# Shorter context prologue (10 blocks instead of 13), with layernorm moved earlier and the first half of the expert weight split brought into the first round

A Trainium2 kernel in raw Bass, reviewed for correctness before it was run.

## The reference

~~~python
import numpy as np
import jax
import jax.numpy as jnp
def _softmax(x, axis=-1):
    return jax.nn.softmax(x, axis=axis)
def _gelu(x):
    return jax.nn.gelu(x, approximate=True)
def _silu(x):
    return jax.nn.silu(x)
def _sigmoid(x):
    return jax.nn.sigmoid(x)
def _layernorm(x, axis=-1, eps=1e-05):
    m = jnp.mean(x, axis=axis, keepdims=True)
    v = jnp.var(x, axis=axis, keepdims=True)
    return (x - m) / jnp.sqrt(v + eps)
def _scatter_add(tgt, idx, src, axis=0):
    return tgt.at[idx].add(src)
def _segment_sum(src, seg, n):
    return jax.ops.segment_sum(src, seg, n)
kernel_name = 'mk_flamingo_gated_d1_seqx_r4_760823'
def setup_inputs(seed: int=0):
    np.random.seed(seed)
    _w = jnp.asarray
    def _rec_inputs():
        import jax
        import jax.numpy as jnp
        _rk = jax.random.key(seed)
        x = -0.0002928 + 1 * jax.random.normal(jax.random.fold_in(_rk, 1), (64, 256, 256), jnp.float32)
        _lenS = 256 - jax.random.randint(jax.random.fold_in(_rk, 7), (64,), 0, max(1, 256 // 4) + 1, jnp.int32)
        _lenS2 = 77 - jax.random.randint(jax.random.fold_in(_rk, 8), (64,), 0, max(1, 77 // 4) + 1, jnp.int32)
        _ctx_1024P = jax.random.normal(jax.random.fold_in(_rk, 11), (64, 16, 256), jnp.float32)
        _ctx_1024c = jax.random.dirichlet(jax.random.fold_in(_rk, 511), 0.3 * jnp.ones((16,), jnp.float32), (64, 77))
        _ctx_1024t = jnp.einsum('bsk,bkd->bsd', _ctx_1024c, _ctx_1024P)
        _ctx_1024t = _ctx_1024t * jax.lax.rsqrt(jnp.mean(jnp.square(_ctx_1024t)) + 1e-12) * 0.953939
        ctx_1024 = -1.39393e-06 + 0.999914 * (_ctx_1024t + 0.3 * jax.random.normal(jax.random.fold_in(_rk, 611), (64, 77, 256), jnp.float32))
        _g = jax.random.normal(jax.random.fold_in(_rk, 9001), (2, 1), jnp.float32)
        _g = jnp.sign(_g) * jnp.maximum(jnp.abs(_g), 1.0) + (_g == 0) * 1.0
        g_xattn = _g[0]
        g_ffn = _g[1]
        return (x, ctx_1024, g_xattn, g_ffn)
    x, ctx_1024, g_xattn, g_ffn = _rec_inputs()
    def _L0_xattn_setup():
        import jax, jax.numpy as jnp
        import numpy as np
        DIM = 256
        HEAD_DIM = 64
        NUM_HEADS = DIM // HEAD_DIM
        EPS = 1e-05
        def rms_norm(x, w):
            xf = x.astype(jnp.float32)
            n = xf * jax.lax.rsqrt(jnp.mean(xf * xf, axis=-1, keepdims=True) + EPS)
            return n.astype(x.dtype) * w.astype(x.dtype)
        key = jax.random.key(seed)
        ks = jax.random.split(key, 8)
        s = 1.0 / np.sqrt(DIM)
        return {'q_input': jax.random.normal(ks[0], (2, 512, DIM), dtype=jnp.float32), 'kv_input': jax.random.normal(ks[1], (2, 512, DIM), dtype=jnp.float32), 'Wq': jax.random.normal(ks[2], (DIM, DIM), dtype=jnp.float32) * s, 'Wkv': jax.random.normal(ks[3], (DIM, 2 * DIM), dtype=jnp.float32) * s, 'Wfc': jax.random.normal(ks[4], (DIM, DIM), dtype=jnp.float32) * s, 'fc_b': jnp.zeros((DIM,), dtype=jnp.float32), 'qn_w': jnp.ones((HEAD_DIM,), dtype=jnp.float32), 'kn_w': jnp.ones((HEAD_DIM,), dtype=jnp.float32)}
    _L0_xattn_all = _L0_xattn_setup()
    _L0_xattn_in = {k: v for k, v in _L0_xattn_all.items() if k in ('Wq', 'Wkv', 'Wfc', 'fc_b', 'qn_w', 'kn_w')}
    del _L0_xattn_all
    def _L0_ffn_setup():
        import jax, jax.numpy as jnp
        import numpy as np
        B, T, D, E, TOP_K = (4, 1024, 256, 8, 2)
        CAPACITY_FACTOR = 1.5
        key = jax.random.key(seed)
        k1, k2, k3 = jax.random.split(key, 3)
        x = jax.random.normal(k1, (B, T, D), dtype=jnp.float32)
        Wr = jax.random.normal(k2, (E, D), dtype=jnp.float32) * 0.02
        We = jax.random.normal(k3, (E, D, D), dtype=jnp.float32) * 0.02
        return {'x': x, 'Wr': Wr, 'We': We}
    _L0_ffn_all = _L0_ffn_setup()
    _L0_ffn_in = {k: v for k, v in _L0_ffn_all.items() if k in ('Wr', 'We')}
    del _L0_ffn_all
    return {'x': x, 'ctx_1024': ctx_1024, 'g_xattn': g_xattn, 'g_ffn': g_ffn, 'L0_xattn_Wq': _L0_xattn_in['Wq'], 'L0_xattn_Wkv': _L0_xattn_in['Wkv'], 'L0_xattn_Wfc': _L0_xattn_in['Wfc'], 'L0_xattn_fc_b': _L0_xattn_in['fc_b'], 'L0_xattn_qn_w': _L0_xattn_in['qn_w'], 'L0_xattn_kn_w': _L0_xattn_in['kn_w'], 'L0_ffn_Wr': _L0_ffn_in['Wr'], 'L0_ffn_We': _L0_ffn_in['We']}
def reference(x, ctx_1024, g_xattn, g_ffn, L0_xattn_Wq, L0_xattn_Wkv, L0_xattn_Wfc, L0_xattn_fc_b, L0_xattn_qn_w, L0_xattn_kn_w, L0_ffn_Wr, L0_ffn_We):
    import jax
    import jax.numpy as jnp
    def _L0_xattn_ref(q_input, kv_input, Wq, Wkv, Wfc, fc_b, qn_w, kn_w):
        import jax, jax.numpy as jnp
        import numpy as np
        DIM = 256
        HEAD_DIM = 64
        NUM_HEADS = DIM // HEAD_DIM
        EPS = 1e-05
        def rms_norm(x, w):
            xf = x.astype(jnp.float32)
            n = xf * jax.lax.rsqrt(jnp.mean(xf * xf, axis=-1, keepdims=True) + EPS)
            return n.astype(x.dtype) * w.astype(x.dtype)
        b, lq, _ = q_input.shape
        lk = kv_input.shape[1]
        q = (q_input @ Wq).reshape(b, lq, NUM_HEADS, HEAD_DIM)
        kv = kv_input @ Wkv
        k, v = jnp.split(kv, 2, axis=-1)
        k = k.reshape(b, lk, NUM_HEADS, HEAD_DIM)
        v = v.reshape(b, lk, NUM_HEADS, HEAD_DIM)
        q = rms_norm(q, qn_w)
        k = rms_norm(k, kn_w)
        scale = 1.0 / np.sqrt(HEAD_DIM)
        scores = jnp.einsum('bqhd,bkhd->bhqk', q, k) * scale
        attn = jax.nn.softmax(scores, axis=-1)
        x = jnp.einsum('bhqk,bkhd->bqhd', attn, v)
        x = x.reshape(b, lq, DIM)
        return x @ Wfc + fc_b
    def _L0_ffn_ref(x, Wr, We):
        import jax, jax.numpy as jnp
        import numpy as np
        B, T, D, E, TOP_K = (4, 1024, 256, 8, 2)
        CAPACITY_FACTOR = 1.5
        Bb, Tt, Dd = x.shape
        Ee = Wr.shape[0]
        K = TOP_K
        C = int(Tt * K / Ee * CAPACITY_FACTOR) + 1
        logits = jnp.einsum('btd,ed->bte', x, Wr)
        top_vals, top_idx = jax.lax.top_k(logits, K)
        w = jax.nn.softmax(top_vals, axis=-1)
        flat_e = top_idx.reshape(Bb, Tt * K)
        oh = jax.nn.one_hot(flat_e, Ee, dtype=jnp.int32)
        pos_all = jnp.cumsum(oh, axis=1) - oh
        pos = jnp.take_along_axis(pos_all, flat_e[..., None], axis=-1)[..., 0]
        keep = pos < C
        b_idx = jnp.arange(Bb, dtype=jnp.int32)[:, None]
        dst = (b_idx * Ee + flat_e) * C + pos
        dst = jnp.where(keep, dst, Bb * Ee * C).reshape(-1)
        x_rep = jnp.repeat(x, K, axis=1).reshape(-1, Dd)
        buf = jnp.zeros((Bb * Ee * C, Dd), dtype=x.dtype).at[dst].add(x_rep, mode='drop')
        expert_in = buf.reshape(Bb, Ee, C, Dd)
        expert_out = jnp.einsum('becd,edf->becf', expert_in, We)
        gathered = jnp.take(expert_out.reshape(Bb * Ee * C, Dd), dst, axis=0, mode='fill', fill_value=0.0)
        gathered = gathered.reshape(Bb, Tt, K, Dd)
        out = jnp.einsum('btk,btkd->btd', w, gathered)
        return out
    x = x + jnp.tanh(g_xattn[0]) * _L0_xattn_ref(_layernorm(x, axis=-1), ctx_1024, L0_xattn_Wq, L0_xattn_Wkv, L0_xattn_Wfc, L0_xattn_fc_b, L0_xattn_qn_w, L0_xattn_kn_w)
    x = x + jnp.tanh(g_ffn[0]) * _L0_ffn_ref(_layernorm(x, axis=-1), L0_ffn_Wr, L0_ffn_We)
    return x
_drawn_inputs = setup_inputs
def setup_inputs(seed=0):
    import zlib
    import numpy as np
    out = dict(_drawn_inputs(seed))
    spreads = {'L0_xattn_fc_b': (0.0, 0.1), 'L0_xattn_qn_w': (1.0, 0.2), 'L0_xattn_kn_w': (1.0, 0.2)}
    factors = {}
    for name, (base, spread) in spreads.items():
        noise = np.random.default_rng([zlib.crc32(name.encode()), seed]).standard_normal(out[name].shape)
        drawn = base * np.exp(spread * noise) if base else spread * noise
        out[name] = jnp.asarray(drawn.astype(out[name].dtype))
    for name, factor in factors.items():
        out[name] = (out[name] * factor).astype(out[name].dtype)
    return out
~~~

## The kernel before

This version passed the check below.

Parts that the change does not touch are left out, as marked.

~~~python
from contextlib import ExitStack
import concourse.bass as bass
from concourse import mybir
F32 = mybir.dt.float32
F32R = mybir.dt.float32r
BF16 = mybir.dt.bfloat16
ALU = mybir.AluOpType
ACT = mybir.ActivationFunctionType
AX = mybir.AxisListType
P = 128
B, LQ, D = 64, 256, 256
LK = 77
H, DH = 4, 64
E, TOPK = 8, 2
CAP = int(LQ * TOPK / E * 1.5) + 1
EPS = 1e-5
KC = D // P
BP = 2
PAIRS = B // BP
SUB = LQ // P
T = BP * SUB
TOK = T * P
HK = H * LK
PC = -(-HK // P)
CTX_ROWS = B * LK
BLOCKS = -(-CTX_ROWS // P)
LOAD = 4
V_HELD = 3
K_HELD = 3
CTX_HELD = 2 * LOAD
FILL_BLOCKS = 13
SPLIT_TERMS = ((0, 0), (0, 1), (1, 0))
BIG = 3.0e38
V_BLOCKS = ((0, 0), (1, 0), (1, 1), (2, 1))
def v_pieces():
    for h in range(H):
        row = h * LK
        while row < (h + 1) * LK:
            c = row // P
            end = min((h + 1) * LK, (c + 1) * P)
            yield V_BLOCKS.index((c, h // 2)), row - c * P, row - h * LK, end - row, h
            row = end
class Pair:
    def __init__(self, j, c):
        self.n = 2 * j + c
        self.half = j + c // 2
        self.parity = c % 2
class Signal:
    def __init__(self, sem, per_pair, unit=1):
        self.sem, self.per_pair, self.unit = sem, per_pair, unit
    def at(self, pair, k=None):
        return (pair.n * self.per_pair + (self.per_pair if k is None else k)) * self.unit
    def before(self, pair, back=1):
        n = pair.n - (back - 1)
        if isinstance(n, int):
            n = max(n, 0)
        return n * (self.per_pair * self.unit)
def build(nc, x, ctx_in, g_xattn, g_ffn, Wq, Wkv, Wfc, fc_b, qn_w, kn_w, Wr, We, out):
    es = ExitStack()
    with es:
        def sb(name, shape, dt=F32):
            return es.enter_context(nc.sbuf_tensor(name, shape, dt))
        def bank(name):
            return es.enter_context(nc.psum_tensor(name, [P, 512], F32))
        def sem(name):
            return es.enter_context(nc.semaphore(name))
# ... lines 67 to 71 left out
        kT_d = nc.dram_tensor("kT_rows", (P, KC, CTX_ROWS), F32, kind="Internal").ap()
        v_d = nc.dram_tensor("v_rows", (CTX_ROWS, 2, D), F32, kind="Internal").ap()
# ... lines 74 to 166 left out
        ROUTE_HALF, GAP_STEP, ROUTE_STEPS = 7, 9, 14
# ... lines 168 to 196 left out
        V_PIECES = list(v_pieces())
# ... lines 198 to 235 left out
        GATE_STEPS = 8
        gate_chain = sig("gate_chain", GATE_STEPS)
        pos_done = sig("pos_done", 1)
        CH = T * E // 2
# ... lines 240 to 255 left out
        FRONT_WEIGHTS = 4
        UNGATED = 2
        STAGE0_USERS = 3
        SLOTS = T * E // 2
# ... lines 260 to 263 left out
        def in_fill(c):
            return c < FILL_BLOCKS
        def cT_psum(c):
            bank = ((bkF, bkC)[c % 2] if in_fill(c) else bkE)
            return bank[:, 0:KC * P].rearrange("p (k r) -> p k r", k=KC)
        def kT_psum(c):
            bank = kv_bank(c) if in_fill(c) else bkE
            return bank[:, 0:KC * P].rearrange("p (m r) -> p m r", m=KC)
        def kv_bank_of(c):
            if not in_fill(c):
                return 0
            return 2 + c % 2 if c >= TWO_BANKS else c % 4
        def kv_bank(c):
            return kv_banks_in_fill[kv_bank_of(c)]
        def kv_bank_user_before(c):
            same = [b for b in range(c) if kv_bank_of(b) == kv_bank_of(c)]
            return same[-1] if same else None
        def ctx_rows_of(c):
            return ctx_sb[:, c % CTX_HELD] if in_fill(c) else ctx_late[:, c % 2]
        def block_of(f):
            c = FILL_BLOCKS - 1 + f.n
            return c if 1 <= f.n and c < BLOCKS else None
        def last_block(f):
            return ((f.n + 1) * BP * LK - 1) // P
        TWO_BANKS, SCORE_BLOCK = 8, 10
        HI_AT = {1: 1, 6: 2, 7: 3}
        LN1_STATS, LN1_SHIFT, LN1_ROWS = 1, 2, 2
        def p_chunks(t):
            return s_bank[t][:, 0:PC * P].rearrange("p (c q) -> p c q", c=PC)
        def o_half(b):
            return o_bank[b][:].rearrange("p (m q) -> p m q", m=KC)
        def front_bank(f, i):
            return (front_banks_in_fill if f.n == 1 else front_banks)[i]
        def qT_half(f, i):
            return front_bank(f, i)[:].rearrange("p (m c) -> p m c", m=KC)
        def product(out, pairs):
            terms = [(l[a], r[b]) for l, r in pairs for a, b in SPLIT_TERMS]
            for i, (l, r) in enumerate(terms):
                mm = nc.tensor.matmul(out, l, r, start=(i == 0), stop=(i == len(terms) - 1))
            return mm
        ZEROS, BIAS_G, SETUP_V = 3, 4, 5
        def tile_before_last(m, t):
            other = y_done[(t + 2) % T]
            return other.before(m) if t < 2 else other.at(m)
        LEAD = 2
        def chunk_of(k, m, p):
            c = k + LEAD
            return (m, c) if c < SLOTS else (p, c - SLOTS)
        def pipeline(engine, fill, step):
            def pair(n):
                return Pair(0, n) if n < PAIRS else None
            fill()
            for n in range(PAIRS):
# ... lines 317 to 319 left out
        def _(sp):
            def load(pair):
                for used in (xb_done, xn1_done):
                    sp.wait_ge(used.sem, used.before(pair, 2))
                    sp.sem_inc(waits_alone, 1)
                sp.dma_start(x_sb[:, pair.parity].rearrange("p (b s) d -> p b (s d)", b=BP),
                             x_v[pair.n]).then_inc(x_in[pair.parity], 16)
            def load_weights(ns):
                for n in ns:
                    view, src = weights[n][0:2]
                    if n == len(weights) - 1:
                        sp.wait_ge(stage_used, STAGE0_USERS)
                    if src.shape[-1] == E:
                        with nc.allow_non_contiguous_dma("router weights, once"):
                            for k in range(KC):
                                sp.dma_start(view[:, k], src[:, k]).then_inc(stage_in[n], 16)
                    else:
                        sp.dma_start(view, src).then_inc(stage_in[n], 16)
            def load_ctx(g):
                if g > 1:
                    sp.wait_ge(cT_ps, (g - 1) * LOAD)
                    sp.sem_inc(waits_alone, 1)
                n = min(LOAD, FILL_BLOCKS - g * LOAD)
                at = g * LOAD % CTX_HELD
                first_row = g * LOAD * P
                sp.dma_start(ctx_sb[:, at:at + n],
                             ctx_rows[first_row:first_row + n * P].rearrange("(j p) d -> p j d", p=P)
                             ).then_inc(ctx_in_sem[g % 2], 16)
            def load_late(c):
                sp.wait_ge(cT_ps, c - 1)
                sp.sem_inc(waits_alone, 1)
                rows = block_rows(c)
                sp.dma_start(ctx_late[0:rows, c % 2], ctx_rows[c * P:c * P + rows]).then_inc(ctx_late_in[c % 2], 16)
            load_weights([0])
            load_ctx(0)
            load(Pair(0, 0))
            with nc.allow_non_contiguous_dma("small one-time loads"):
                for dst, src in ((tanh_g[:, 0:1], g_xattn.partition_broadcast(P)),
                                 (tanh_g[:, 1:2], g_ffn.partition_broadcast(P)),
                                 (bias_bc[:], fc_b.partition_broadcast(P)),
                                 (qk_w[0:DH, 0:1], qn_w.rearrange("(d o) -> d o", o=1)),
                                 (qk_w[DH:P, 0:1], qn_w.rearrange("(d o) -> d o", o=1)),
                                 (qk_w[0:DH, 1:2], kn_w.rearrange("(d o) -> d o", o=1)),
                                 (qk_w[DH:P, 1:2], kn_w.rearrange("(d o) -> d o", o=1))):
                    sp.dma_start(dst, src).then_inc(w_in, 16)
            load_weights([1])
            load_ctx(1)
            load_weights(range(UNGATED, FRONT_WEIGHTS))
            load(Pair(0, 1))
            load_weights([FRONT_WEIGHTS])
            def store_v(c):
                rows, at = block_rows(c), c % V_HELD
# ... lines 372 to 394 left out
            def put_v(f):
                sp.wait_ge(o_ps.sem, o_ps.before(f))
                sp.sem_inc(waits_alone, 1)
                for block, row, k, n, h in V_PIECES:
                    for a in range(2):
                        sp.dma_start(vf[row:row + n, a * BP:(a + 1) * BP, block, (h % 2) * DH:(h % 2 + 1) * DH].bitcast(F32),
                                     v_of[f.n][k:k + n, a, :, h * DH:(h + 1) * DH]).then_inc(v_put.sem, 16)
            def store(pair, b):
                for t in range(b * SUB, (b + 1) * SUB):
                    sp.wait_ge(y_done[t].sem, y_done[t].at(pair))
                    sp.sem_inc(waits_alone, 1)
                sp.dma_start(out_v[pair.n][:, b], y[:, b * SUB:(b + 1) * SUB].rearrange("p s d -> p (s d)")
# ... lines 407 to 446 left out
        def _(pool):
# ... lines 448 to 460 left out
            def pow_m_half(dst, src, n, parts):
                return nc.gpsimd.tensor_tensor(dst, src, minus_half[0:parts, 0:n], ALU.pow)
            def ln1(f):
                pool.wait_ge(var1_done.sem, var1_done.at(f))
                pool.wait_ge(xn1_done.sem, xn1_done.before(f))
                pow_m_half(rstd1[:], ve1[:], T, P).then_inc(rstd1_done.sem, 1)
            def make_xb(f, t):
                pool.wait_ge(setup_v, BIAS_G)
                pool.wait_ge(x1_done.sem, x1_done.before(f))
                nc.gpsimd.tensor_tensor(xb[:, t], x_sb[:, f.parity, t], bias_g[:], ALU.add
                                        ).then_inc(xb_done.sem, 1)
            def ln2(p):
                pool.wait_ge(var2_done.sem, var2_done.at(p))
                pool.wait_ge(xn2_done.sem, xn2_done.before(p))
                pow_m_half(rstd2[:], ve2[:], T, P).then_inc(rstd2_done.sem, 1)
            def k_rsqrt(c):
                rows, at = block_rows(c), c % 2
                pool.wait_ge(k_ss_done, c + 1)
# ... lines 479 to 509 left out
            def slots(m, p, f):
                if f:
                    ln1(f)
                if m:
                    finish_tile(m, 0)
                if p:
                    ln2(p)
                if f and block_of(f):
                    k_rsqrt(block_of(f))
                if m:
                    finish_tile(m, 1)
# ... lines 521 to 523 left out
                    q_rsqrt(f, 1)
                    make_xb(f, 1)
                    make_xb(f, 3)
                    make_xb(f, 2)
                    normalise(f, 0)
                    normalise(f, 1)
                    normalise(f, 2)
                    normalise(f, 3)
                if m:
                    finish_tile(m, 2)
                    finish_tile(m, 3)
            def first_round(f, g):
                k_rsqrt(0)
                k_rsqrt(1)
                ln1(f)
                k_rsqrt(2)
                k_rsqrt(3)
                q_rsqrt(f, 0)
                k_rsqrt(4)
                q_rsqrt(f, 1)
                for c in range(5, SCORE_BLOCK):
                    k_rsqrt(c)
                ln1(g)
                for t in range(T):
                    if SCORE_BLOCK + t < FILL_BLOCKS:
                        k_rsqrt(SCORE_BLOCK + t)
                    normalise(f, t)
                for t in range(T):
                    make_xb(f, t)
            def second_round(p, f):
                ln2(p)
                q_rsqrt(f, 0)
                if block_of(f):
                    k_rsqrt(block_of(f))
                q_rsqrt(f, 1)
                for t in range(T):
                    make_xb(f, t)
                for t in range(T):
                    normalise(f, t)
            def fill():
                first_round(Pair(0, 0), Pair(0, 1))
                second_round(Pair(0, 0), Pair(0, 1))
            def step(m, p, f, ahead):
                slots(m, p, f)
            pipeline(pool, fill, step)
        @block.scalar
        def _(act):
            def gates():
                act.wait_ge(w_in, 16 * 7)
                nc.scalar.activation(tanh_g[:], tanh_g[:], ACT.Tanh).then_inc(tanh_ready, 1)
                act.wait_ge(tanh_ready, 1)
            def weights_hi(ns):
                for n in ns:
                    view, src, scale, w = weights[n]
                    act.wait_ge(stage_in[n], 16 * (KC if src.shape[-1] == E else 1))
                    if scale is None:
                        nc.scalar.activation(w[:, 0], view, ACT.Copy).then_inc(hi_ready, 1)
                    else:
                        nc.scalar.activation(w[:, 0], view, ACT.Copy, scale=scale).then_inc(hi_ready, 1)
            def copy(dst, src, **kw):
                return nc.scalar.activation(dst, src, ACT.Copy, **kw)
            def ln1(f):
                act.wait_ge(shift1_done.sem, shift1_done.at(f))
                act.wait_ge(xT_ps.sem, xT_ps.before(f))
                act.wait_ge(qT_ps.sem, qT_ps.before(f))
                for t in range(T):
                    nc.scalar.activation(xn1[:, t], x_sb[:, f.parity, t], ACT.Identity,
                                         scale=rstd1[:, t:t + 1], bias=shift1[:, t:t + 1]
                                         ).then_inc(xn1_done.sem, 1)
            def ln2(p):
                act.wait_ge(shift2_done.sem, shift2_done.at(p))
                act.wait_ge(x2T_ps.sem, x2T_ps.before(p))
# ... lines 596 to 612 left out
                nc.scalar.activation(k_sq[0:rows, c % 3], bank[:, 0:D], ACT.Square).then_inc(k_sq_done, 1)
                if c >= V_HELD:
                    act.wait_ge(v_stored[c % V_HELD], stored(c - V_HELD, V_HELD))
                copy(v_nat[0:rows, c % V_HELD, 0], bank[:, D:2 * D]).then_inc(v_hi, 1)
            def kT_part(c):
                rows = block_rows(c)
                act.wait_ge(kT_ps, c + 1)
                if c >= K_HELD:
                    act.wait_ge(kT_stored[c % K_HELD], stored(c - K_HELD, K_HELD))
                copy(kT_sb[:, c % K_HELD, :, 0:rows],
                     kT_psum(c)[:, :, 0:rows],
                     scale=qk_w[:, 2:3]).then_inc(kT_copied, 1)
            def contexts(blocks):
                for i in blocks:
                    if i + 1 < FILL_BLOCKS:
                        ctx_hi(i + 1)
                    if i == 2:
                        act.wait_ge(setup_v, SETUP_V)
                    if i >= 2:
                        kT_part(i - 2)
                    if i < FILL_BLOCKS:
                        kv(i)
                    if i in HI_AT:
                        weights_hi([HI_AT[i]])
            def xT_part(f, k):
                act.wait_ge(xT_ps.sem, xT_ps.at(f, k + 1))
                act.wait_ge(q_ps.sem, q_ps.before(f))
                copy(xT[:, 0, k], front_bank(f, k)[:]).then_inc(xT_hi.sem, 1)
            def q(f, i):
                act.wait_ge(q_ps.sem, q_ps.at(f, i + 1))
                act.wait_ge(q_ss_done.sem, q_ss_done.before(f))
                nc.scalar.activation(q_sq[:, i], front_bank(f, i)[:], ACT.Square).then_inc(q_sq_done.sem, 1)
                act.wait_ge(xT_ps.sem, xT_ps.at(f))
                copy(q_nat[:, 2 * i:2 * i + 2], front_bank(f, i)[:].rearrange("p (t d) -> p t d", d=D)
                     ).then_inc(q_nat_done.sem, 1)
            def q_part(f, i):
                act.wait_ge(qT_ps.sem, qT_ps.at(f, i + 1))
                act.wait_ge(s_ps.sem, s_ps.before(f))
                copy(qT[:, :, i * LQ:(i + 1) * LQ], qT_half(f, i)).then_inc(qT_done.sem, 1)
            def exps(f, t):
# ... lines 653 to 655 left out
                for h in range(H):
                    ins = nc.scalar.activation(probs[:, t, h * LK:(h + 1) * LK],
                                               s_bank[t][:, h * LK:(h + 1) * LK], ACT.Exp,
                                               scale=q_r[:, t, h:h + 1], bias=s_bias[:, t, h:h + 1],
                                               accum_out=p_sum[:, t, h:h + 1])
                ins.then_inc(exp_done.sem, 1)
# ... lines 662 to 756 left out
                    chunk(k, m, p)
                    if f:
                        pT_part(f, 2)
                        pT_part(f, 3)
                if k == 15:
                    chunk(k, m, p)
                    if f:
                        o_part(f, 0)
            def first_round(f, g):
                ctx_hi(0)
                weights_hi([0])
                gates()
                contexts(range(0, 3))
                ln1(f)
                xT_part(f, 0)
                xT_part(f, 1)
                contexts(range(3, 4))
                q(f, 0)
                contexts(range(4, 5))
                q(f, 1)
                q_part(f, 0)
                contexts(range(5, 6))
                q_part(f, 1)
                contexts(range(6, SCORE_BLOCK))
                ln1(g)
                for t in range(T):
                    exps(f, t)
                    contexts(range(SCORE_BLOCK + t, SCORE_BLOCK + t + 1))
                contexts(range(SCORE_BLOCK + T, FILL_BLOCKS + 2))
                for t in range(T):
                    pT_part(f, t)
                xT_part(g, 0)
                xT_part(g, 1)
                o_part(f, 0)
            def second_round(p, f):
                o_part(p, 1)
                if block_of(f):
                    ctx_hi(block_of(f))
                q(f, 0)
                if block_of(f):
                    kv(block_of(f))
                weights_hi([FRONT_WEIGHTS, FRONT_WEIGHTS + 1])
                q(f, 1)
                q_part(f, 0)
                ln2(p)
                if block_of(f):
                    kT_part(block_of(f))
                q_part(f, 1)
                x2T_part(p, 0)
                x2T_part(p, 1)
                exps(f, 0)
                logits(p)
                exps(f, 1)
                exps(f, 2)
                exps(f, 3)
                router_exp(p)
                for t in range(T):
                    pT_part(f, t)
                experts(p, 1)
                o_part(f, 0)
            def fill():
                first_round(Pair(0, 0), Pair(0, 1))
                second_round(Pair(0, 0), Pair(0, 1))
            def step(m, p, f, ahead):
                for k in range(SLOTS):
# ... lines 822 to 824 left out
        def _(dve):
# ... lines 826 to 828 left out
            def gated_constants():
                dve.wait_ge(tanh_ready, 1)
                nc.vector.tensor_scalar(bias_g[:], bias_bc[:], tanh_g[:, 0:1], None, ALU.mult
                                        ).then_inc(setup_v, 1)
                nc.vector.scalar_tensor_tensor(out=qk_w[:, 2:3], in0=qk_w[:, 0:1], scalar=float(DH) ** -0.5,
                                               in1=qk_w[:, 1:2], op0=ALU.mult, op1=ALU.mult
                                               ).then_inc(setup_v, 1)
            def weights_lo(ns):
                for n in ns:
                    view, _, scale, w = weights[n]
                    dve.wait_ge(hi_ready, n + 1)
                    if scale is None:
                        nc.vector.tensor_tensor(w[:, 1], view, w[:, 0].bitcast(F32), ALU.subtract
                                                ).then_inc(stage_used, 1)
                    else:
                        nc.vector.scalar_tensor_tensor(out=w[:, 1], in0=view, scalar=scale,
                                                       in1=w[:, 0].bitcast(F32), op0=ALU.mult,
                                                       op1=ALU.subtract).then_inc(stage_used, 1)
            def expert_lo(k, ep):
                dve.wait_ge(hi_ready, FRONT_WEIGHTS + k + 1)
                pair = slice(ep * 2 * D, (ep + 1) * 2 * D)
                nc.vector.scalar_tensor_tensor(out=we[:, 1, k, pair], in0=stage[:, 1 - k, pair],
                                               scalar=tanh_g[:, 1:2], in1=we[:, 0, k, pair].bitcast(F32),
                                               op0=ALU.mult, op1=ALU.subtract).then_inc(stage_used, 1)
            def lo(dst, src, hi):
                return nc.vector.tensor_tensor(dst, src, hi.bitcast(F32), ALU.subtract)
            def layernorm_stats(pair, src, stats, mv, ve, stats_done, var_done, tiles):
                for t in tiles:
                    nc.vector.bn_stats(stats[:, t], src[:, t]).then_inc(stats_done.sem, 1)
                for t in tiles:
                    dve.wait_ge(stats_done.sem, stats_done.at(pair, t + 1))
                    dve.sem_inc(waits_alone, 1)
                    nc.vector.bn_aggr(mv[:, t], stats[:, t]).then_inc(var_done.sem, 1)
                if tiles[-1] == T - 1:
                    dve.wait_ge(var_done.sem, var_done.at(pair, T))
                    nc.vector.tensor_scalar(ve[:], mv[:, :, 1], EPS, None, ALU.add).then_inc(var_done.sem, 1)
            def ln1(f):
                dve.wait_ge(x_in[f.parity], 16 * f.half + 16)
                dve.wait_ge(xn1_done.sem, xn1_done.before(f))
                layernorm_stats(f, x_sb[:, f.parity], stats1, mv1, ve1, stats1_done, var1_done, range(T))
            def shift(mv, rstd, dst):
                return nc.vector.scalar_tensor_tensor(out=dst, in0=mv[:, :, 0], scalar=-1.0, in1=rstd[:],
                                                      op0=ALU.mult, op1=ALU.mult)
            def ln1_shift(f):
                dve.wait_ge(rstd1_done.sem, rstd1_done.at(f))
                shift(mv1, rstd1, shift1[:]).then_inc(shift1_done.sem, 1)
# ... lines 875 to 905 left out
            def k_scale(c):
                rows = block_rows(c)
                dve.wait_ge(k_r_done, c + 1)
                nc.vector.tensor_tensor(
                    kn[0:rows, c % 3].rearrange("k (h d) -> k h d", d=DH),
                    kv_bank(c)[0:rows, 0:D].rearrange("k (h d) -> k h d", d=DH),
                    k_r[0:rows, c % 2].unsqueeze(2).to_broadcast([rows, H, DH]), ALU.mult).then_inc(kn_done, 1)
            def contexts(blocks):
                for i in blocks:
                    if i + 1 < FILL_BLOCKS:
                        ctx_lo(i + 1)
                    if 1 <= i < FILL_BLOCKS + 1:
                        k_scale(i - 1)
                    if i < FILL_BLOCKS:
                        kv(i)
                    if i in HI_AT:
                        weights_lo([HI_AT[i]])
            def xT_part(f, k):
                dve.wait_ge(xT_hi.sem, xT_hi.at(f, k + 1))
                lo(xT[:, 1, k], front_bank(f, k)[:], xT[:, 0, k]).then_inc(xT_lo.sem, 1)
            def q_sums(f, i):
                dve.wait_ge(q_sq_done.sem, q_sq_done.at(f, i + 1))
                dve.wait_ge(q_ve_done.sem, q_ve_done.before(f))
                nc.vector.tensor_reduce(q_ss[:, i * SUB * H:(i + 1) * SUB * H],
                                        q_sq[:, i].rearrange("p (g d) -> p g d", d=DH), AX.X, ALU.add
                                        ).then_inc(q_ss_done.sem, 1)
            def q_mean(f, i):
                dve.wait_ge(q_ss_done.sem, q_ss_done.at(f, i + 1))
                dve.wait_ge(q_r_done.sem, q_r_done.before(f))
                dve.wait_ge(exp_done.sem, exp_done.before(f))
                half = slice(i * SUB * H, (i + 1) * SUB * H)
                nc.vector.tensor_scalar(q_ve[:, half], q_ss[:, half], 1.0 / DH, EPS, ALU.mult, ALU.add
                                        ).then_inc(q_ve_done.sem, 1)
# ... lines 939 to 1113 left out
                    pT_part(f, 1)
                if k == 14:
                    if p:
                        gates(p)
                        kept_gates(p)
                    if f and f.n > 0:
                        pT_part(f, 2)
                        pT_part(f, 3)
                    chunk(k, m, p)
                    if f:
                        o_part(f, 0)
            def first_round(f, g):
                weights_lo([0])
                ctx_lo(0)
                gated_constants()
                contexts(range(0, 2))
                ln1(f)
                contexts(range(2, 3))
                ln1_shift(f)
                xT_part(f, 0)
                xT_part(f, 1)
                contexts(range(3, 4))
                q_sums(f, 0)
                q_mean(f, 0)
                contexts(range(4, 5))
                q_sums(f, 1)
                q_mean(f, 1)
                contexts(range(5, SCORE_BLOCK))
                ln1(g)
                row_max(f, 0)
                ln1_shift(g)
                contexts(range(SCORE_BLOCK, SCORE_BLOCK + 1))
                for t in range(1, T):
                    row_max(f, t)
                    contexts(range(SCORE_BLOCK + t, SCORE_BLOCK + t + 1))
                    inverse(f, t - 1)
                contexts(range(SCORE_BLOCK + T, FILL_BLOCKS + 1))
                inverse(f, T - 1)
                for t in range(T):
# ... lines 1153 to 1156 left out
            def second_round(p, f):
                o_part(p, 1)
                if block_of(f):
                    ctx_lo(block_of(f))
                q_sums(f, 0)
                q_mean(f, 0)
                if block_of(f):
                    kv(block_of(f))
                residual(p, 0)
                residual(p, 1)
                if block_of(f):
                    k_scale(block_of(f))
                q_sums(f, 1)
                q_mean(f, 1)
                ln2_shift(p)
                for ep in range(E // 2):
                    expert_lo(0, ep)
                expert_lo(1, 0)
                expert_lo(1, 1)
                x2T_part(p, 0)
                x2T_part(p, 1)
                row_max(f, 0)
                expert_lo(1, 2)
                expert_lo(1, 3)
                for t in range(1, T):
                    row_max(f, t)
                inverse(f, 0)
                route(p, 0)
                inverse(f, 1)
# ... lines 1186 to 1194 left out
            def fill():
                first_round(Pair(0, 0), Pair(0, 1))
                second_round(Pair(0, 0), Pair(0, 1))
            def step(m, p, f, ahead):
# ... lines 1199 to 1202 left out
        def _(pe):
            pe.wait_ge(const_ready, 4 + E + 3)
            def moe(m, c):
                t, ep = c // (E // 2), c % (E // 2)
                if c == 0:
                    pe.wait_ge(stage_used, FRONT_WEIGHTS + KC * (E // 2))
                    pe.wait_ge(x2T_lo.sem, x2T_lo.at(m))
                if c % 2 == 0:
# ... lines 1211 to 1214 left out
                product(bkM[c % 2][:], [
                    ([lhs[:, a, k, t * P:(t + 1) * P] for a in range(2)],
                     [we[:, a, k, ep * 512:(ep + 1) * 512] for a in range(2)]) for k in range(KC)]).then_inc(moe_ps.sem, 1)
            def fc(p, i):
                pe.wait_ge(o_lo.sem, o_lo.at(p, i + 1))
# ... lines 1220 to 1224 left out
            def ctx_transpose(c):
                rows = block_rows(c)
                if in_fill(c):
                    if c % LOAD == 0:
                        pe.wait_ge(ctx_in_sem[c // LOAD % 2], 16 * (c // LOAD // 2 + 1))
                    if c > 1:
                        pe.wait_ge(cT_lo, c - 1)
                else:
                    pe.wait_ge(ctx_late_in[c % 2], 16 * ((c - FILL_BLOCKS) // 2 + 1))
                    pe.wait_ge(pT_lo.sem, pT_lo.at(Pair(0, c - FILL_BLOCKS)))
                for k in range(KC):
                    tr = pe.transpose(cT_psum(c)[:, k, 0:rows], ctx_rows_of(c)[0:rows, k * P:(k + 1) * P],
                                      ident[0:rows, 0:rows])
                tr.then_inc(cT_ps, 1)
            def kv(c):
                rows, at = block_rows(c), c % 2
                pe.wait_ge(cT_lo, c + 1)
                other = kv_bank_user_before(c)
                if other is not None:
                    pe.wait_ge(kT_copied, other + 1)
                product(kv_bank(c)[0:rows, :], [
                    ([cT[:, at, a, k, 0:rows] for a in range(2)],
                     [wkv[:, a, k] for a in range(2)]) for k in range(KC)]).then_inc(kv_ps, 1)
            def k_transpose(c):
                rows = block_rows(c)
                pe.wait_ge(kn_done, c + 1)
                pe.wait_ge(v_lo, c + 1)
                for m in range(KC):
                    tr = pe.transpose(kT_psum(c)[:, m, 0:rows], kn[0:rows, c % 3, m * P:(m + 1) * P],
                                      ident[0:rows, 0:rows])
                tr.then_inc(kT_ps, 1)
            def contexts(blocks):
                for i in blocks:
                    if i + 1 < FILL_BLOCKS:
                        ctx_transpose(i + 1)
                    if 2 <= i < FILL_BLOCKS + 2:
                        k_transpose(i - 2)
                    if i < FILL_BLOCKS:
                        kv(i)
            def x_transpose(f):
# ... lines 1265 to 1272 left out
            def q(f, i):
# ... lines 1274 to 1278 left out
                mm.then_inc(q_ps.sem, 1)
            def q_transpose(f, i):
                pe.wait_ge(q_nat_done.sem, q_nat_done.at(f, i + 1))
                pe.wait_ge(q_sq_done.sem, q_sq_done.at(f, i + 1))
# ... lines 1283 to 1287 left out
            def scores(f, t):
# ... lines 1289 to 1292 left out
                pe.wait_ge(kd_in.sem, kd_in.at(f))
                pe.wait_ge(qT_done.sem, qT_done.at(f, 1 if t == 0 else SUB))
                for m in range(KC):
                    mm = pe.matmul(s_bank[t][:, m * 2 * LK:(m + 1) * 2 * LK], qT[:, m, t * P:(t + 1) * P],
# ... lines 1297 to 1390 left out
                    if f.n > 0:
                        p_transpose(f, 2)
                        p_transpose(f, 3)
                    attend(f, 0, 0, p)
                    attend(f, 1, 0, p)
                if k == 15 and f:
                    attend(f, 0, 1, p)
                    attend(f, 1, 1, p)
            def first_round(f, g):
                for _ in range(17):
                    pe.matmul(bkA[:, 0:P], ident[:], ident[:], start=True, stop=True)
                ctx_transpose(0)
                pe.wait_ge(stage_used, 1)
                contexts(range(0, 3))
                x_transpose(f)
                contexts(range(3, 4))
                pe.wait_ge(stage_used, UNGATED)
                q(f, 0)
                contexts(range(4, 5))
                q(f, 1)
                q_transpose(f, 0)
                contexts(range(5, 6))
                q_transpose(f, 1)
                contexts(range(6, SCORE_BLOCK))
                pe.wait_ge(kT_copied, TWO_BANKS - 2)
                for t in range(T):
                    scores(f, t)
                contexts(range(SCORE_BLOCK, FILL_BLOCKS + 2))
                pe.wait_ge(kT_copied, FILL_BLOCKS)
                x_transpose(g)
                pe.wait_ge(setup_v, ZEROS)
# ... lines 1422 to 1425 left out
                    attend(f, 1, b, None)
                if block_of(g):
                    ctx_transpose(block_of(g))
            def second_round(p, f):
                q(f, 0)
                if block_of(f):
                    kv(block_of(f))
                pe.wait_ge(stage_used, FRONT_WEIGHTS)
                fc(p, 0)
                fc(p, 1)
                q(f, 1)
                q_transpose(f, 0)
                if block_of(f):
                    k_transpose(block_of(f))
                q_transpose(f, 1)
                x2_transpose(p, 0)
                x2_transpose(p, 1)
                scores(f, 0)
                logits(p)
                for t in range(1, T):
                    scores(f, t)
                logits_transpose(p)
                moe(p, 0)
                moe(p, 1)
                for t in range(T):
                    p_transpose(f, t)
                positions(p)
# ... lines 1453 to 1455 left out
            def fill():
                first_round(Pair(0, 0), Pair(0, 1))
                second_round(Pair(0, 0), Pair(0, 1))
            def step(m, p, f, ahead):
                for k in range(SLOTS):
                    slot(k, m, p, f)
            pipeline(pe, fill, step)
INPUTS = ["x", "ctx_1024", "g_xattn", "g_ffn", "L0_xattn_Wq", "L0_xattn_Wkv", "L0_xattn_Wfc",
          "L0_xattn_fc_b", "L0_xattn_qn_w", "L0_xattn_kn_w", "L0_ffn_Wr", "L0_ffn_We"]
def kernel(**inputs):
# ... lines 1466 to 1470 left out
    for name in INPUTS:
        a = np.ascontiguousarray(inputs[name])
        arrays[f"in_{name}"] = a
        args.append(nc.dram_tensor(f"in_{name}", a.shape, mybir.dt.from_np(a.dtype), kind="ExternalInput").ap())
    out = nc.dram_tensor("out", (B, LQ, D), F32, kind="ExternalOutput").ap()
# ... lines 1476 to 1479 left out
~~~

## The change

The change shortens the pipeline fill by preparing only ten context blocks up front and leaving the remaining 29 to `second_round` and the steady-state steps, one block per pair. The first pair's input is loaded before the context, and its layernorm runs first on DVE and Pool. The hi/lo split of the first half of the expert weights moves into the context loop at blocks 5 to 8, where engines have spare time. In the second round, `ln2` and the late block's K transpose are reordered so that the query path is not held up.

~~~diff
--- before.py
+++ after.py
@@ -27,9 +27,9 @@
 LOAD = 4
 V_HELD = 3
 K_HELD = 3
 CTX_HELD = 2 * LOAD
-FILL_BLOCKS = 13
+FILL_BLOCKS = 10
 SPLIT_TERMS = ((0, 0), (0, 1), (1, 0))
 BIG = 3.0e38
 V_BLOCKS = ((0, 0), (1, 0), (1, 1), (2, 1))
 def v_pieces():
@@ -285,10 +285,10 @@
             return c if 1 <= f.n and c < BLOCKS else None
         def last_block(f):
             return ((f.n + 1) * BP * LK - 1) // P
         TWO_BANKS, SCORE_BLOCK = 8, 10
-        HI_AT = {1: 1, 6: 2, 7: 3}
-        LN1_STATS, LN1_SHIFT, LN1_ROWS = 1, 2, 2
+        HI_AT = {1: 1, 3: 2, 4: 3}
+        EXPERT_HI_AT = {5 + ep: (0, ep) for ep in range(E // 2)}
         def p_chunks(t):
             return s_bank[t][:, 0:PC * P].rearrange("p (c q) -> p c q", c=PC)
         def o_half(b):
             return o_bank[b][:].rearrange("p (m q) -> p m q", m=KC)
@@ -350,10 +350,10 @@
                 sp.sem_inc(waits_alone, 1)
                 rows = block_rows(c)
                 sp.dma_start(ctx_late[0:rows, c % 2], ctx_rows[c * P:c * P + rows]).then_inc(ctx_late_in[c % 2], 16)
             load_weights([0])
+            load(Pair(0, 0))
             load_ctx(0)
-            load(Pair(0, 0))
             with nc.allow_non_contiguous_dma("small one-time loads"):
                 for dst, src in ((tanh_g[:, 0:1], g_xattn.partition_broadcast(P)),
                                  (tanh_g[:, 1:2], g_ffn.partition_broadcast(P)),
                                  (bias_bc[:], fc_b.partition_broadcast(P)),
@@ -532,30 +532,26 @@
                 if m:
                     finish_tile(m, 2)
                     finish_tile(m, 3)
             def first_round(f, g):
-                k_rsqrt(0)
-                k_rsqrt(1)
                 ln1(f)
-                k_rsqrt(2)
-                k_rsqrt(3)
+                for c in range(0, 4):
+                    k_rsqrt(c)
                 q_rsqrt(f, 0)
                 k_rsqrt(4)
                 q_rsqrt(f, 1)
-                for c in range(5, SCORE_BLOCK):
+                for c in range(5, FILL_BLOCKS):
                     k_rsqrt(c)
                 ln1(g)
                 for t in range(T):
-                    if SCORE_BLOCK + t < FILL_BLOCKS:
-                        k_rsqrt(SCORE_BLOCK + t)
                     normalise(f, t)
                 for t in range(T):
                     make_xb(f, t)
             def second_round(p, f):
-                ln2(p)
                 q_rsqrt(f, 0)
                 if block_of(f):
                     k_rsqrt(block_of(f))
+                ln2(p)
                 q_rsqrt(f, 1)
                 for t in range(T):
                     make_xb(f, t)
                 for t in range(T):
@@ -621,8 +617,13 @@
                     act.wait_ge(kT_stored[c % K_HELD], stored(c - K_HELD, K_HELD))
                 copy(kT_sb[:, c % K_HELD, :, 0:rows],
                      kT_psum(c)[:, :, 0:rows],
                      scale=qk_w[:, 2:3]).then_inc(kT_copied, 1)
+            def expert_hi(k, ep):
+                act.wait_ge(stage_in[FRONT_WEIGHTS + k], 16)
+                pair = slice(ep * 2 * D, (ep + 1) * 2 * D)
+                nc.scalar.activation(we[:, 0, k, pair], stage[:, 1 - k, pair], ACT.Copy, scale=tanh_g[:, 1:2]
+                                     ).then_inc(hi_ready, 1)
             def contexts(blocks):
                 for i in blocks:
                     if i + 1 < FILL_BLOCKS:
                         ctx_hi(i + 1)
@@ -633,8 +634,10 @@
                     if i < FILL_BLOCKS:
                         kv(i)
                     if i in HI_AT:
                         weights_hi([HI_AT[i]])
+                    if i in EXPERT_HI_AT:
+                        expert_hi(*EXPERT_HI_AT[i])
             def xT_part(f, k):
                 act.wait_ge(xT_ps.sem, xT_ps.at(f, k + 1))
                 act.wait_ge(q_ps.sem, q_ps.before(f))
                 copy(xT[:, 0, k], front_bank(f, k)[:]).then_inc(xT_hi.sem, 1)
@@ -765,10 +768,11 @@
             def first_round(f, g):
                 ctx_hi(0)
                 weights_hi([0])
                 gates()
-                contexts(range(0, 3))
+                contexts(range(0, 1))
                 ln1(f)
+                contexts(range(1, 3))
                 xT_part(f, 0)
                 xT_part(f, 1)
                 contexts(range(3, 4))
                 q(f, 0)
@@ -794,15 +798,15 @@
                     ctx_hi(block_of(f))
                 q(f, 0)
                 if block_of(f):
                     kv(block_of(f))
-                weights_hi([FRONT_WEIGHTS, FRONT_WEIGHTS + 1])
+                weights_hi([FRONT_WEIGHTS + 1])
                 q(f, 1)
                 q_part(f, 0)
                 ln2(p)
+                q_part(f, 1)
                 if block_of(f):
                     kT_part(block_of(f))
-                q_part(f, 1)
                 x2T_part(p, 0)
                 x2T_part(p, 1)
                 exps(f, 0)
                 logits(p)
@@ -844,9 +848,9 @@
                         nc.vector.scalar_tensor_tensor(out=w[:, 1], in0=view, scalar=scale,
                                                        in1=w[:, 0].bitcast(F32), op0=ALU.mult,
                                                        op1=ALU.subtract).then_inc(stage_used, 1)
             def expert_lo(k, ep):
-                dve.wait_ge(hi_ready, FRONT_WEIGHTS + k + 1)
+                dve.wait_ge(hi_ready, FRONT_WEIGHTS + (E // 2 if k else ep) + 1)
                 pair = slice(ep * 2 * D, (ep + 1) * 2 * D)
                 nc.vector.scalar_tensor_tensor(out=we[:, 1, k, pair], in0=stage[:, 1 - k, pair],
                                                scalar=tanh_g[:, 1:2], in1=we[:, 0, k, pair].bitcast(F32),
                                                op0=ALU.mult, op1=ALU.subtract).then_inc(stage_used, 1)
@@ -919,8 +923,10 @@
                     if i < FILL_BLOCKS:
                         kv(i)
                     if i in HI_AT:
                         weights_lo([HI_AT[i]])
+                    if i in EXPERT_HI_AT:
+                        expert_lo(*EXPERT_HI_AT[i])
             def xT_part(f, k):
                 dve.wait_ge(xT_hi.sem, xT_hi.at(f, k + 1))
                 lo(xT[:, 1, k], front_bank(f, k)[:], xT[:, 0, k]).then_inc(xT_lo.sem, 1)
             def q_sums(f, i):
@@ -1122,15 +1128,14 @@
                     chunk(k, m, p)
                     if f:
                         o_part(f, 0)
             def first_round(f, g):
+                ln1(f)
                 weights_lo([0])
+                ln1_shift(f)
                 ctx_lo(0)
                 gated_constants()
-                contexts(range(0, 2))
-                ln1(f)
-                contexts(range(2, 3))
-                ln1_shift(f)
+                contexts(range(0, 3))
                 xT_part(f, 0)
                 xT_part(f, 1)
                 contexts(range(3, 4))
                 q_sums(f, 0)
@@ -1168,10 +1173,8 @@
                     k_scale(block_of(f))
                 q_sums(f, 1)
                 q_mean(f, 1)
                 ln2_shift(p)
-                for ep in range(E // 2):
-                    expert_lo(0, ep)
                 expert_lo(1, 0)
                 expert_lo(1, 1)
                 x2T_part(p, 0)
                 x2T_part(p, 1)
@@ -1237,8 +1240,10 @@
                                       ident[0:rows, 0:rows])
                 tr.then_inc(cT_ps, 1)
             def kv(c):
                 rows, at = block_rows(c), c % 2
+                if c == 0:
+                    pe.wait_ge(stage_used, 1)
                 pe.wait_ge(cT_lo, c + 1)
                 other = kv_bank_user_before(c)
                 if other is not None:
                     pe.wait_ge(kT_copied, other + 1)
@@ -1399,9 +1404,8 @@
             def first_round(f, g):
                 for _ in range(17):
                     pe.matmul(bkA[:, 0:P], ident[:], ident[:], start=True, stop=True)
                 ctx_transpose(0)
-                pe.wait_ge(stage_used, 1)
                 contexts(range(0, 3))
                 x_transpose(f)
                 contexts(range(3, 4))
                 pe.wait_ge(stage_used, UNGATED)
@@ -1434,11 +1438,11 @@
                 fc(p, 0)
                 fc(p, 1)
                 q(f, 1)
                 q_transpose(f, 0)
+                q_transpose(f, 1)
                 if block_of(f):
                     k_transpose(block_of(f))
-                q_transpose(f, 1)
                 x2_transpose(p, 0)
                 x2_transpose(p, 1)
                 scores(f, 0)
                 logits(p)
~~~

## The check

The check is the build for the chip, then a run in the instruction-level simulator with its race detector on. The run must end, and the outputs must be finite and agree with the reference within bounds. The ways it can end:

A. it passes
B. a data race: two accesses to the same memory (SBUF, PSUM or DRAM) that nothing orders, a PSUM bank conflict among them
C. a semaphore race: a wait that different increments can meet, or an increment or clear that is not ordered with a wait and can change what the wait sees
D. deadlock or hang: instructions wait on each other for ever, whether the build finds the cycle, the simulator stops, or the run times out
E. NaN or inf turns up in an output or on the way
F. wrong values: finite, but they differ from the reference by more than the check allows
G. a read of memory that was never written or still holds another tile's data, or an access out of bounds
H. the build refuses the kernel: no space, an operand or instruction that the hardware rules do not allow, or a check of the builder such as low-precision accumulation
I. the chip stops the program with an error

## The review, before the run

**Highest risk: loops written around both `SCORE_BLOCK` and `FILL_BLOCKS`.** `SCORE_BLOCK` stays 10 and `T` is 4, while `FILL_BLOCKS` falls from 13 to 10. Each engine walks `contexts(i)` for its own range, so the per-engine bounds have to agree.

- PE runs `contexts(range(SCORE_BLOCK, FILL_BLOCKS + 2))`, so i = 10, 11. Its guard `2 <= i < FILL_BLOCKS + 2` gives `k_transpose(8)` and `k_transpose(9)`. `kT_ps` ends the first round at 10.
- DVE runs i = 10 to 13. `1 <= i < FILL_BLOCKS + 1` admits only i = 10, which is `k_scale(9)`. Safe.
- Pool now ends its loop at `FILL_BLOCKS`. Safe.
- ACT runs `exps(f, t)` and then `contexts(range(SCORE_BLOCK + t, SCORE_BLOCK + t + 1))` for t = 0..3, so i = 10, 11, 12, 13. Its guard is only `if i >= 2: kT_part(i - 2)`, with no upper bound.

ACT therefore calls `kT_part(8)`, `kT_part(9)`, `kT_part(10)` and `kT_part(11)`. With 13 blocks, i = 10..13 plus the trailing i = 14 gave exactly blocks 8..12. With 10 blocks the trailing range(14, 12) is empty, but the loop itself overshoots by two.

After `exps(f, 2)`, `kT_part(10)` executes `act.wait_ge(kT_ps, c + 1)`, a wait for 11. The eleventh increment is `k_transpose(10)`, which PE issues only in `second_round` through `block_of(f)`.

PE cannot get there. Its first round still has to `attend` pair 0. That needs the ACT `pT_part` copies, which follow this loop, and the probabilities from `exps(f, 3)`, which sits behind the blocked wait.

Independently, `k_transpose(10)` needs `kn_done`. That needs `kv(10)`, which needs the context split that starts with ACT's own `ctx_hi(block_of(f))` in `second_round`. ACT is waiting for work that depends on its own later instruction. No timing breaks this cycle.

**Checked and consistent**

- `hi_ready`: four front weights reach 4, `expert_hi(0, 0..3)` reach 5..8, and weight 5 reaches 9. `expert_lo` waits for 5 + ep when k = 0 and for 9 when k = 1. They match.
- `stage_used`: 4 + 4 + 4 = 12, equal to `FRONT_WEIGHTS + KC * (E // 2)`. The stage-0 reload still waits for `STAGE0_USERS`.
- `kv` on PE now carries the `stage_used` wait for c = 0. The transposes before it do not need weights.
- New start order: DVE `ln1(f)` needs only x, and Pool `ln1(f)` comes first. `ln1_shift` precedes ACT's `ln1`. `gated_constants` precedes `contexts`, so `SETUP_V` = 5 is met at i = 2. No cycle here.
- Pool `k_rsqrt(0..3)` before `q_rsqrt(f, 0)` agrees with DVE, which runs `contexts` up to i = 3 before `q_sums(f, 0)`.
- KV banks: blocks 4 and 5 are the last users of banks 0 and 1, and `kT_copied >= 6` covers them. Blocks 8 and 9 use banks 2 and 3.
- Late context: c = 10 and 11 wait for 16 and c = 12 waits for 32 on the parity semaphores. The counts are right.
- Coverage: pair n prepares block 9 + n, so block 38 is prepared at n = 29. Pair 31 is the first to need it.
- Second round: PE and ACT both put `q_transpose`/`q_part(f, 1)` before the late K block. They agree, though the run does not reach this code.
- `load_ctx(2)` would load two blocks. Its caller is not shown, so a fixed call for group 3 cannot be excluded.
- The hi/lo arithmetic is unchanged, so numerics raise no new concern.

**Least trusted place:** ACT's unbounded `if i >= 2: kT_part(i - 2)` under the loop of `SCORE_BLOCK + t`.

A 3%, B 1%, C 1%, D 92%, E 0%, F 1%, G 1%, H 1%, I 0%

Forecast: D.

## The result

The version deadlocked.

~~~text
DeadlockException: Deadlock detected!
simulate(): machine quiescent with 22 timeline(s) still parked — deadlock:
  core 0 I-16797: parked on DeviceAcquire { device: Engine { engine: PE, component: WAIT_STAGE }, role: OTHER, parts: DeviceParts { mask: 65535, mode: 0 } }
  core 0 I-16797: parked on SemWait { wait: SyncWait { sync_type: semaphore, id: 164, ant_name: Some("probs_done"), wait_mode: sem_ge_imm, wait_value: Some(4), wait_reg: None }, receive_overhead_ns: 29 }
  core 0 I-16798: parked on DeviceAcquire { device: Engine { engine: PE, component: WAIT_STAGE }, role: OTHER, parts: DeviceParts { mask: 65535, mode: 0 } }
  core 0 I-16799: parked on DeviceAcquire { device: Engine { engine: PE, component: WAIT_STAGE }, role: OTHER, parts: DeviceParts { mask: 65535, mode: 0 } }
  core 0 I-16801: parked on DeviceAcquire { device: Engine { engine: PE, component: WAIT_STAGE }, role: OTHER, parts: DeviceParts { mask: 65535, mode: 0 } }
  core 0 I-179: parked on SemWait { wait: SyncWait { sync_type: semaphore, id: 126, ant_name: Some("xb_done"), wait_mode: sem_ge_imm, wait_value: Some(4), wait_reg: None }, receive_overhead_ns: 0 }
  core 0 I-1982: parked on SemWait { wait: SyncWait { sync_type: semaphore, id: 163, ant_name: Some("p_inv_done"), wait_mode: sem_ge_imm, wait_value: Some(4), wait_reg: None }, receive_overhead_ns: 35 }
  core 0 I-1984: parked on DeviceAcquire { device: Engine { engine: Pool, component: WAIT_STAGE }, role: OTHER, parts: DeviceParts { mask: 65535, mode: 0 } }
  core 0 I-4908: parked on SemWait { wait: SyncWait { sync_type: semaphore, id: 141, ant_name: Some("kT_ps"), wait_mode: sem_ge_imm, wait_value: Some(11), wait_reg: None }, receive_overhead_ns: 4 }
  core 0 I-9483: parked on SemWait { wait: SyncWait { sync_type: semaphore, id: 162, ant_name: Some("exp_done"), wait_mode: sem_ge_imm, wait_value: Some(4), wait_reg: None }, receive_overhead_ns: 7 }
  core 0 I-9485: parked on DeviceAcquire { device: Engine { engine: DVE, component: WAIT_STAGE }, role: OTHER, parts: DeviceParts { mask: 65535, mode: 0 } }
  core 0 I-9487: parked on DeviceAcquire { device: Engine { engine: DVE, component: WAIT_STAGE }, role: OTHER, parts: DeviceParts { mask: 65535, mode: 0 } }
  core 0 I-9489: parked on DeviceAcquire { device: Engine { engine: DVE, component: WAIT_STAGE }, role: OTHER, parts: DeviceParts { mask: 65535, mode: 0 } }
  core 0 I-9491: parked on DeviceAcquire { device: Engine { engine: DVE, component: WAIT_STAGE }, role: OTHER, parts: DeviceParts { mask: 65535, mode: 0 } }
[cut]
~~~

## The repair

A later version passed the same check. Against the failing version:

~~~diff
--- before.py
+++ after.py
@@ -623,19 +623,19 @@
                 pair = slice(ep * 2 * D, (ep + 1) * 2 * D)
                 nc.scalar.activation(we[:, 0, k, pair], stage[:, 1 - k, pair], ACT.Copy, scale=tanh_g[:, 1:2]
                                      ).then_inc(hi_ready, 1)
             def contexts(blocks):
                 for i in blocks:
                     if i + 1 < FILL_BLOCKS:
                         ctx_hi(i + 1)
                     if i == 2:
                         act.wait_ge(setup_v, SETUP_V)
-                    if i >= 2:
+                    if 2 <= i < FILL_BLOCKS + 2:
                         kT_part(i - 2)
                     if i < FILL_BLOCKS:
                         kv(i)
                     if i in HI_AT:
                         weights_hi([HI_AT[i]])
                     if i in EXPERT_HI_AT:
                         expert_hi(*EXPERT_HI_AT[i])
             def xT_part(f, k):
                 act.wait_ge(xT_ps.sem, xT_ps.at(f, k + 1))
~~~

## Why

The fault is on ACT, where a loop bound on one constant meets a guard that lacks the other. In `first_round`, ACT runs `exps(f, t)` and then `contexts(range(SCORE_BLOCK + t, SCORE_BLOCK + t + 1))` for t = 0..3, so i takes the values 10, 11, 12 and 13. `SCORE_BLOCK` stays 10, and the change lowers `FILL_BLOCKS` from 13 to 10. Inside ACT's `contexts`, the K copy has only a lower bound:

`if i >= 2:`
`kT_part(i - 2)`

With 13 fill blocks these four trips copied blocks 8 to 11, and the trailing `range(SCORE_BLOCK + T, FILL_BLOCKS + 2)` gave i = 14 and block 12. Every block lay in the fill. With 10 fill blocks the trailing range is range(14, 12), which is empty. The trips at i = 12 and 13 still ask for blocks 10 and 11, which the fill does not prepare.

The order on ACT is `exps(f, 0)`, block 8, `exps(f, 1)`, block 9, `exps(f, 2)`, then `kT_part(10)`. Its line `act.wait_ge(kT_ps, c + 1)` waits for 11. Each `k_transpose` adds one to `kT_ps`. PE's first round stops at `k_transpose(9)`, so the count stands at 10.

The holder is `k_transpose(10)`. PE issues it in `second_round`, where `block_of(Pair(0, 1))` is 10 - 1 + 1 = 10. ACT's waiter comes before `exps(f, 3)` in code order, and PE's holder comes after PE's first-round work on the probabilities. The printed waits join the two:

- `exp_done` rises by one per `exps`, so it stands at 3. A wait for 4 is parked beside DVE instructions, where `inverse(f, T - 1)` follows.
- A wait for `p_inv_done` of 4 is parked beside a Pool instruction, which fits `normalise(f, 3)`.
- PE's I-16797 waits for `probs_done` of 4. PE therefore never reaches `second_round`.
- `xb_done` of 4 fits SP's `load` of pair 2: `before(pair, 2)` is (2 - 1) * 4. Pool's `make_xb` calls come after its `normalise` calls.

The message for I-4908, `kT_ps` with `wait_value: Some(11)`, is the root. The others follow from it.

The repair is one line, `if 2 <= i < FILL_BLOCKS + 2:`, the same bound PE's `contexts` already had. At i = 10 and 11 it still gives blocks 8 and 9, the last of the fill. At i = 12 and 13 it gives nothing. Block 10 is then copied once, by ACT's own `kT_part(block_of(f))` in `second_round`.

This is a cure. The removed calls were work that did not belong to the fill, and `second_round` and, presumably, later steps do it in its place. The printed diff against the failing version contains nothing else. The new load order, the earlier layernorm, the expert split and the second-round reordering are therefore no part of the deadlock, and they pass with the guard in place.

The evidence leaves small things open. The message does not name the engine of I-4908, and the bodies of `exps`' waits, `inverse`, `normalise` and `p_transpose` are left out. Their places in the chain are read from call order and wait values. The list is also cut before all 22 parked timelines are printed.

## On a chip

By the code, a chip would hang too: ACT's semaphore wait for 11 depends on a PE instruction that itself depends on ACT's later `exps(f, 3)`, so no timing can release it. The Trainium skill's page "Debugging Trainium Hangs" names an unsatisfiable set of semaphore waits as a usual cause of kernel hangs, and an execute that outlives its timeout ends as `NRT_TIMEOUT` or status 1204. Not run on a chip.

## The review in hindsight

The review named the cause, the line and the letter. The deciding step was to write out the values of i on each engine with `SCORE_BLOCK` = 10 and `FILL_BLOCKS` = 10, and to compare the guards: PE and DVE have an upper bound in `FILL_BLOCKS`, while ACT has only `if i >= 2`. It predicted `kT_part(10)` after `exps(f, 2)` and a wait for 11; I-4908 shows that wait.

The review gave two reasons why PE cannot reach `second_round`: the ACT `pT_part` copies that `attend` needs, and the probabilities from `exps(f, 3)`. The run shows PE parked on the second, on `probs_done` at 4.

The doubt about "a fixed call for group 3" of `load_ctx` was not borne out: the repair leaves those lines alone and the check passes.

## What to carry to other kernels

When a block count shrinks, write out the index values of every loop that mixes it with another constant, once for each engine, and compare the guards inside each engine's version of the helper. A guard without an upper bound can be correct only because the old count covered the loop. A wait for the count plus one, whose increment another engine issues in a later phase, closes a cycle as soon as that phase depends on work behind the wait. In a deadlock list, look for the wait whose value exceeds what its producer can issue in the current phase; here that was the root and the other waits read followed from it.
